# A change to a kernel

A Trainium2 kernel in raw Bass. Each change is traced through the code before it is run; then its result is given, and at the end why.

## The inputs

From the reference program:

~~~python
kernel_name = 'mk_metaformer_d2_conv_nchw256_64aa11'
~~~

The reference program's inputs, by name, type and shape:

~~~text
x: float32 [4, 256, 32, 32]
L0_conv_ln_g: float32 [256]
L0_conv_ln_b: float32 [256]
L0_conv_w_in: float32 [256, 1024]
L0_conv_w_conv: float32 [512, 1, 3, 3]
L0_conv_b_conv: float32 [512]
L0_conv_w_xproj: float32 [4, 48, 512]
L0_conv_w_dt: float32 [4, 512, 16]
L0_conv_b_dt: float32 [4, 512]
L0_conv_A_log: float32 [4, 512, 16]
L0_conv_Ds: float32 [4, 512]
L0_conv_onorm_g: float32 [512]
L0_conv_onorm_b: float32 [512]
L0_conv_w_out: float32 [512, 256]
L0_ffn_Wr: float32 [256, 8]
L0_ffn_br: float32 [8]
L0_ffn_W1: float32 [8, 256, 256]
L0_ffn_b1: float32 [8, 256]
L0_ffn_g1: float32 [8, 256]
L0_ffn_be1: float32 [8, 256]
L0_ffn_m1: float32 [8, 256]
L0_ffn_v1: float32 [8, 256]
L0_ffn_W2: float32 [8, 256, 256]
L0_ffn_b2: float32 [8, 256]
L0_ffn_g2: float32 [8, 256]
L0_ffn_be2: float32 [8, 256]
L0_ffn_m2: float32 [8, 256]
L0_ffn_v2: float32 [8, 256]
L0_ffn_Wo: float32 [8, 256, 256]
L0_ffn_bo: float32 [8, 256]
L1_ffn_router_w: float32 [8, 256]
L1_ffn_w1: float32 [8, 682, 256]
L1_ffn_w2: float32 [8, 256, 682]
L1_ffn_w3: float32 [8, 682, 256]
~~~

## The kernel

This version passes the check below. Parts that the changes do not touch are left out, as marked.

~~~python
import concourse.bass as bass
from concourse import mybir
from contextlib import ExitStack
F32 = mybir.dt.float32
BF16 = mybir.dt.bfloat16
ALU = mybir.AluOpType
ACT = mybir.ActivationFunctionType
AX_X = mybir.AxisListType.X
P = 128
B, C, H, W = 4, 256, 32, 32
L = H * W
DI = 2 * C
DB = DI // P
NST = 16
NE = 8
# ... lines 16 to 27 stand in the diff
        def ps(name, shape):
            return ctx.enter_context(nc.psum_tensor("fr_" + name, shape, F32))
        def sem(name):
# ... lines 31 to 327 stand in the diff
    IMG = 16
    NG = B * IMG
    NK = NG // DB
    NU = NG * NST
    TB = L // P
# ... lines 333 to 337 left out
    DT_AT, DELTA_AT, TURN_AT, XP_AT, BT_AT, TAB_AT, TAB_SPAN = 1, 6, 10, (3, 6), 12, 3, 25
    with ExitStack() as ctx:
        numbers = []
        def sb(name, shape, dt=F32):
            return ctx.enter_context(nc.sbuf_tensor("sc_" + name, shape, dt))
        def ps(name, shape):
            return ctx.enter_context(nc.psum_tensor("sc_" + name, shape, F32))
        def sem(name):
            s = ctx.enter_context(nc.semaphore("sc_" + name))
            numbers.append(s.num)
            return s
        src = sb("src", [P, SRC, L])
        yacc = sb("yacc", [P, TB, DI])
        wx = sb("wx", [P, 4, DB, ROWS])
        wdt = sb("wdt", [ROWS, 4, DI])
# ... lines 353 to 357 left out
        ident = sb("ident", [P, P])
# ... lines 359 to 372 left out
        s_w, s_yst, s_cst, s_aexp = sem("weights_in"), sem("y_stored"), sem("consts"), sem("a_exp")
        s_out, s_back = sem("half_sum_out"), sem("half_sum_turned")
# ... lines 375 to 405 left out
        def halves(ap):
            return ap.rearrange("p (h l) -> p h l", h=2)
# ... lines 408 to 597 left out
        def _(act):
# ... lines 599 to 625 left out
            def softplus(g):
                _, k, c = info(g)
                bias = bdt[:, k, c:c + 1]
# ... lines 629 to 747 left out
        def _(dve):
# ... lines 749 to 755 left out
            op.then_inc(s_cst, 1)
            def scan(U):
# ... lines 758 to 772 left out
                dve.tensor_tensor_scan(ordered(out), ordered(decay), ordered(inputs), 0.0,
                                       ALU.mult, ALU.add).then_inc(s_h, 1)
            def outputs(U):
# ... lines 776 to 779 left out
                dve.tensor_tensor(hc[:, U % HCS, :], tile("x", U), crow[:, U % CRING, :], ALU.mult).then_inc(s_hv, 1)
            def drain(g):
# ... lines 782 to 791 left out
                dve.tensor_tensor(out, yps[:], out, ALU.add).then_inc(s_drd, 1)
# ... lines 793 to 801 left out
def mix_stage(nc, ysum_d, sz_d, xu_d, on_d, wout_d, ident, wr_d, br_d, x1, tn, w0, w0t):
    CB = C // P
    TB = L // P
    VT = 2 * DB
    with ExitStack() as ctx:
        def sb(name, shape, dt=F32):
            return ctx.enter_context(nc.sbuf_tensor("mx_" + name, shape, dt))
        def ps(name, shape):
            return ctx.enter_context(nc.psum_tensor("mx_" + name, shape, F32))
        def sem(name):
            return ctx.enter_context(nc.semaphore("mx_" + name))
# ... lines 813 to 819 stand in the diff
        bsu = sb("bsu", [P, TB, 6])
        mv = sb("mv", [P, 2, TB, 2])
        sd = sb("sd", [P, 2, TB])
        rs = sb("rs", [P, 2, TB])
        ong = sb("ong", [P, DB, 2])
# ... lines 825 to 827 left out
        ones = sb("ones", [1, P])
        eps = sb("eps", [P, 1])
# ... lines 830 to 833 left out
        tps = ps("tps", [P, 2, L // 2])
        outp = ps("outp", [P, TB, C])
        tbp = ps("tbp", [P, 2, L // 2])
        s_w, s_sz, s_xu, s_cst = sem("weights_in"), sem("sz_in"), sem("xu_in"), sem("consts")
        s_y = [sem(f"y_in{k}") for k in range(2)]
        s_bst, s_mv, s_sda, s_rsa = [sem("gate_" + n) for n in ("stats", "meanvar", "dev", "rdev")]
        s_yn, s_yt, s_yb, s_yg = sem("gate_normed"), sem("gate_turned"), sem("gate_affine"), sem("gated")
        s_out, s_x1 = sem("projected"), sem("x1")
        s_bsu, s_mw, s_sdb, s_rsb, s_tnt = [sem("tok_" + n) for n in ("stats", "meanvar", "dev", "rdev", "normed")]
        s_tb, s_tn = sem("tn_turned"), sem("tn")
        s_fs, s_lg, s_sm, s_ex, s_wt = sem("feat"), sem("logits"), sem("softmax"), sem("exp"), sem("w0t_psum")
        s_w0t = sem("w0t")
        def halves(ap):
            return ap.rearrange("p (h l) -> p h l", h=2)
        def lgp(t):
            return outp[:, 0, t * NE:(t + 1) * NE]
        def part(ap, v):
# ... lines 851 to 853 left out
        def _(sp):
# ... lines 855 to 857 left out
            for dst, s in ((ong, on_d), (wout, wout_d), (wr, wr_d), (br, br_d)):
                sp.dma_start(dst[:], s).then_inc(s_w, 16)
            sp.dma_start(sz[:], sz_d[0]).then_inc(s_sz, 16)
            sp.dma_start(xu[:], xu_d[0]).then_inc(s_xu, 16)
            y_in(1)
            for i in range(1, B):
# ... lines 864 to 867 left out
                sp.dma_start(sz[:], sz_d[i]).then_inc(s_sz, 16)
                sp.wait_ge(s_out, TB * i)
                sp.dma_start(xu[:], xu_d[i]).then_inc(s_xu, 16)
        @block.tensor
        def _(pe):
            def turns(i):
                for v in range(VT):
# ... lines 875 to 878 left out
                    for t in range(TB // 2):
                        mm = pe.transpose(tps[:, v % 2, t * P:(t + 1) * P],
                                          y[:, i % 2, h * (TB // 2) + t, c * P:(c + 1) * P], ident[:])
                    mm.then_inc(s_yt, 1)
            def project(i):
                pe.wait_ge(s_xu, 16 * i + 16)
                for t in range(TB):
                    if t % (TB // 2) == 0:
                        pe.wait_ge(s_yg, VT * i + DB * (t // (TB // 2) + 1))
                    if i > 0:
                        pe.wait_ge(s_x1, TB // 2 * (i - 1) + t // 2 + 1)
# ... lines 890 to 899 stand in the diff
                    c, h = u // 2, u % 2
                    if 2 * CB * i + u >= 2:
                        pe.wait_ge(s_tn, 2 * CB * i + u - 1)
                    for t in range(TB // 2):
                        mm = pe.transpose(tbp[:, u % 2, t * P:(t + 1) * P],
                                          tnt[:, h * (TB // 2) + t, c * P:(c + 1) * P], ident[:])
                    mm.then_inc(s_tb, 1)
            pe.wait_ge(s_w, 16 * 4)
            for i in range(B):
                turns(i)
                if i > 0:
                    turn_back(i - 1)
                project(i)
            turn_back(B - 1)
            pe.wait_ge(s_cst, 2)
            pe.wait_ge(s_fs, 4)
            for t in range(TB):
# ... lines 917 to 919 left out
                mm = pe.matmul(lgp(t), ones[0:1, :], br[:], start=False, stop=True)
            mm.then_inc(s_lg, 1)
            pe.wait_ge(s_sm, 5)
            for t in range(TB):
                mm = pe.transpose(tps[0:NE, t // 4, t % 4 * P:(t % 4 + 1) * P], w0[:, t, :], ident[:])
            mm.then_inc(s_wt, 1)
        @block.scalar
        def _(act):
            def deviation(i):
                act.wait_ge(s_mv, i + 1)
                act.activation(sd[:, 0, :], mv[:, 0, :, 1], ACT.Sqrt, bias=eps[:]).then_inc(s_sda, 1)
            def affine(i):
                if i > 0:
                    act.wait_ge(s_yg, VT * i)
                for v in range(VT):
                    c = v % DB
                    act.wait_ge(s_yt, VT * i + v + 1)
                    act.activation(part(ya, v), tps[:, v % 2, :], ACT.Identity, scale=ong[:, c, 0:1],
                                   bias=ong[:, c, 1:2]).then_inc(s_yb, 1)
            def residual(i):
                for t in range(0, TB, 2):
                    act.wait_ge(s_out, TB * i + t + 2)
                    act.activation(x1[:, i * TB + t:i * TB + t + 2, :], outp[:, t:t + 2, :], ACT.Copy).then_inc(s_x1, 1)
                act.wait_ge(s_mw, i + 1)
                act.activation(sd[:, 1, :], mv[:, 1, :, 1], ACT.Sqrt, bias=eps[:]).then_inc(s_sdb, 1)
            act.wait_ge(s_cst, 2)
            act.wait_ge(s_w, 16 * 4)
# ... lines 947 to 955 left out
            act.activation(w0t[:], tps[0:NE].rearrange("p a b -> p (a b)"), ACT.Copy).then_inc(s_w0t, 1)
# ... lines 957 to 968 left out
        def _(dve):
            def stats(i):
                dve.wait_ge(s_y[i % 2], 16 * (i // 2) + 16)
                if i > 0:
                    dve.wait_ge(s_sda, i)
                for t in range(TB):
                    op = dve.bn_stats(bst[:, t, :], y[:, i % 2, t, :])
                op.then_inc(s_bst, 1)
                dve.wait_ge(s_bst, i + 1)
                for t in range(TB):
                    op = dve.bn_aggr(mv[:, 0, t, :], bst[:, t, :])
                op.then_inc(s_mv, 1)
            def normalise(i):
                dve.wait_ge(s_sda, i + 1)
                dve.reciprocal(rs[:, 0, :], sd[:, 0, :]).then_inc(s_rsa, 1)
                dve.wait_ge(s_rsa, i + 1)
                for t in range(TB):
                    dve.tensor_scalar(y[:, i % 2, t, :], y[:, i % 2, t, :], mv[:, 0, t, 0:1], rs[:, 0, t:t + 1],
                                      ALU.subtract, ALU.mult).then_inc(s_yn, 1)
# ... lines 988 to 1006 left out
            def turned(i):
                for u in range(2 * CB):
                    c, h = u // 2, u % 2
                    dve.wait_ge(s_tb, 2 * CB * i + u + 1)
                    dve.tensor_copy(tn[:, c, i * L + h * (L // 2):i * L + (h + 1) * (L // 2)],
                                    tbp[:, u % 2, :]).then_inc(s_tn, 1)
# ... lines 1013 to 1048 left out
def soft_stage(nc, w1_d, w2_d, wo_d, bn_d, bo_d, tn, x1, w0, w0t, cleared_d, x2_d):
    CB = C // P
# ... lines 1051 to 1057 left out
    with ExitStack() as ctx:
        def sb(name, shape, dt=F32):
            return ctx.enter_context(nc.sbuf_tensor("so_" + name, shape, dt))
        def ps(name, shape):
            return ctx.enter_context(nc.psum_tensor("so_" + name, shape, F32))
        def sem(name):
            return ctx.enter_context(nc.semaphore("so_" + name))
# ... lines 1065 to 1071 left out
        eps = sb("eps", [P, 1])
# ... lines 1073 to 1086 left out
        s_w, s_eps, s_bn, s_sd = sem("weights_in"), sem("eps"), sem("bn_step"), sem("bn_dev")
# ... lines 1088 to 1293 left out
    CB = C // P
    TB = L // P
    HB = TB // 2
    with ExitStack() as ctx:
        def sb(name, shape, dt=F32):
            return ctx.enter_context(nc.sbuf_tensor("dc_" + name, shape, dt))
        def ps(name, shape):
            return ctx.enter_context(nc.psum_tensor("dc_" + name, shape, F32))
        def sem(name):
            return ctx.enter_context(nc.semaphore("dc_" + name))
# ... lines 1304 to 1312 left out
        bst = sb("bst", [P, 2, TB, 6])
        mv = sb("mv", [P, 2, TB, 2])
        sd = sb("sd", [P, 2, TB])
        rs = sb("rs", [P, 2, TB])
        nm = sb("nm", [P, 2, TB])
        eps = sb("eps", [P, 2])
# ... lines 1319 to 1327 left out
        s_w, s_cst = sem("weights_in"), sem("consts")
        s_st, s_mv, s_sd, s_rs, s_nm = [[sem(f"norm{r}_{n}") for r in range(2)] for n in
                                       ("stats", "meanvar", "dev", "rdev", "shift")]
# ... lines 1331 to 1336 left out
        def turned(rows, w):
            return rows.rearrange("(h t w) c -> w h t c", h=H, w=4)[w]
# ... lines 1339 to 1343 left out
            def x_in(i):
                for w in range(4):
                    sp.dma_start(xw[w * W:(w + 1) * W, i % 2], turned(x2_d[i], w)).then_inc(s_xw[i % 2], 16)
# ... lines 1347 to 1405 left out
            def deviation(i, r):
                act.wait_ge(s_mv[r], i + 1)
                act.activation(sd[:, r, :], mv[:, r, :, 1], ACT.Sqrt, bias=eps[:, r:r + 1]).then_inc(s_sd[r], 1)
            def normalise(i):
                act.wait_ge(s_nm[0], i + 1)
                for t in range(TB):
                    if i > 0 and t % HB == 0:
                        act.wait_ge(s_wp, 2 * (i - 1) + t // HB + 1)
                    act.activation(v[:, t, :], x1[:, i * TB + t, :], ACT.Identity, scale=rs[:, 0, t:t + 1],
                                   bias=nm[:, 0, t:t + 1]).then_inc(s_v, 1)
# ... lines 1416 to 1542 left out
SLOT_TILE = 256
# ... lines 1544 to 1547 left out
    TB, FULL = TOKEN_BLOCKS, B * L // SLOT_TILE
    with ExitStack() as ctx:
        def sb(name, shape, dt=F32):
            return ctx.enter_context(nc.sbuf_tensor("di_" + name, shape, dt))
        def ps(name, shape):
            return ctx.enter_context(nc.psum_tensor("di_" + name, shape, F32))
        def sem(name):
            return ctx.enter_context(nc.semaphore("di_" + name))
        table = sb("table", [P, FULL + TILES + 1])
        upper = sb("upper", [P, P])
        ones = sb("ones", [P, P])
# ... lines 1559 to 1571 left out
        before = ps("before", [P, TB, NE])
# ... lines 1573 to 1602 left out
            def spread(ap, dim, shape):
                return ap.unsqueeze(dim).to_broadcast(shape)
# ... lines 1605 to 1646 left out
    CB = C // P
# ... lines 1648 to 1659 left out
        def sb(name, shape, dt=F32):
            return ctx.enter_context(nc.sbuf_tensor("mo_" + name, shape, dt))
        def ps(name, shape):
            return ctx.enter_context(nc.psum_tensor("mo_" + name, shape, F32))
        def sem(name):
            return ctx.enter_context(nc.semaphore("mo_" + name))
# ... lines 1666 to 1671 left out
        xt = sb("xt", [P, 2, 2, CB, SLOT_TILE], F32R)
# ... lines 1673 to 1684 left out
        s_tp, s_xhi, s_xlo, s_up, s_a1 = [sem(n) for n in ("turned", "rows_hi", "rows_lo", "up_psum", "silu")]
# ... lines 1686 to 1743 left out
            def turn(t, j, r):
                pe.wait_ge(s_xr[j], 16 * r + 16)
                wait(pe, s_xlo, t)
                for c in range(CB):
                    for h in range(NB):
                        mm = pe.transpose(tp[:, c, h * P:(h + 1) * P], xr[j][:, h, c * P:(c + 1) * P], ident[:])
                mm.then_inc(s_tp, 1)
# ... lines 1751 to 1858 left out
def combine_stage(nc, ident, x1, slots, gsel, y_d, out_d):
    CB = C // P
    TB = L // P
    QB = TB // 2
    with ExitStack() as ctx:
        def sb(name, shape, dt=F32):
            return ctx.enter_context(nc.sbuf_tensor("co_" + name, shape, dt))
        def sem(name):
            return ctx.enter_context(nc.semaphore("co_" + name))
# ... lines 1868 to 1872 left out
        s_a0, s_acc, s_tp, s_xo = [sem(n) for n in ("first", "sum", "turned", "result")]
        s_out = [sem(f"stored{k}") for k in range(2)]
# ... lines 1875 to 1877 left out
        def _(sp):
            for b in range(B):
                sp.wait_ge(s_xo, 2 * b + 2)
                sp.dma_start(out_d[b].rearrange("(c p) l -> p c l", p=P), xo[:, b % 2]).then_inc(s_out[b % 2], 16)
            for k in range(2):
                sp.wait_ge(s_out[k], 16 * B // 2)
# ... lines 1884 to 1891 left out
        def _(pe):
            for q in range(2 * B):
                if q >= 2:
                    pe.wait_ge(s_xo, q - 1)
                for j in range(QB):
                    t = QB * q + j
                    pe.wait_ge(s_acc, t + 1)
                    for c in range(CB):
                        out = tp[:, q % 2, c, j * P:(j + 1) * P]
                        pe.matmul(out, x1[:, t, c * P:(c + 1) * P], ident[:], start=True, stop=False,
                                  is_transpose=True, skip_group_check=True)
                        mm = pe.matmul(out, acc[:, t % TB, c * P:(c + 1) * P], ident[:], start=False, stop=True,
                                       is_transpose=True, skip_group_check=True)
                mm.then_inc(s_tp, 1)
        @block.scalar
        def _(act):
            for t in range(TOKEN_BLOCKS):
# ... lines 1909 to 1911 left out
                act.activation(acc0[:, t % TB, :], y[:, t, 0, :], ACT.Copy, scale=gsel[:, 0, t:t + 1]).then_inc(s_a0, 1)
        @block.vector
        def _(dve):
            def result(q):
                b, h = q // 2, q % 2
                dve.wait_ge(s_tp, q + 1)
                if b >= 2:
                    dve.wait_ge(s_out[b % 2], 16 * (b // 2))
                dst = xo[:, b % 2].rearrange("p c (h w) -> p c w h", w=W)[:, :, h * (W // 2):(h + 1) * (W // 2), :]
                dve.tensor_copy(dst, tp[:, q % 2].rearrange("p c (w h) -> p c w h", h=H)).then_inc(s_xo, 1)
            for q in range(2 * B):
                for j in range(QB):
# ... lines 1924 to 1926 left out
                    if t >= TB:
                        dve.wait_ge(s_tp, (t - TB) // QB + 1)
                    dve.scalar_tensor_tensor(out=acc[:, t % TB, :], in0=y[:, t, 1, :], scalar=gsel[:, 1, t:t + 1],
                                             in1=acc0[:, t % TB, :], op0=ALU.mult, op1=ALU.add).then_inc(s_acc, 1)
                if q > 0:
# ... lines 1932 to 1939 stand in the diff
    rows_d = nc.dram_tensor("scratch_rows", [2, 2 * NST, L], F32, kind="Internal").ap()
    used = front_stage(nc, a["x"], a["w_in"], a["ln"], a["w_conv"], a["b_conv"], a["identity"], xu_d, xc_d, sz_d)
    with nc.Block() as block:
        @block.gpsimd
        def _(pool):
            pool.sem_clear(used)
    used = scan_stage(nc, xc_d, a["w_xproj"], a["w_dt"], a["b_dt"], a["A_log"], a["Ds"], a["identity"], rows_d, turn_d, ysum_d)
    sorted_d, y_d = [nc.dram_tensor(f"scratch_{n}", [TILES * SLOT_TILE, C], F32, kind="Internal").ap()
                     for n in ("sorted", "y")]
    x2_d, g_d = [nc.dram_tensor(f"scratch_{n}", [B, L, C], F32, kind="Internal").ap() for n in ("x2", "g")]
    with ExitStack() as ctx:
        def sb(name, shape, dt=F32, within=ctx):
            return within.enter_context(nc.sbuf_tensor("keep_" + name, shape, dt))
        T = B * L
        ident = sb("identity", [P, P])
        x1 = sb("residual", [P, TOKEN_BLOCKS, C])
        s_ident = ctx.enter_context(nc.semaphore("identity_in"))
        with nc.Block() as block:
            @block.sync
            def _(sp):
                sp.dma_start(ident[:], a["identity"]).then_inc(s_ident, 16)
# ... lines 1961 to 1964 left out
        with ExitStack() as layer0:
            tn = sb("normed", [P, C // P, T], within=layer0)
# ... lines 1967 to 1981 left out
def front_layout(x, w_in, ln_g, ln_b, w_conv, b_conv):
    import numpy as np
    xl = x.reshape(B, C // P, P, L).transpose(0, 2, 1, 3)
    win = w_in.reshape(C // P, P, 2 * DI).transpose(1, 0, 2)
    lng = np.stack([ln_g, ln_b], -1).reshape(C // P, P, 2).transpose(1, 0, 2)
    wcv = w_conv.reshape(DB, P, 9).transpose(1, 0, 2)
    bcv = b_conv.reshape(DB, P).T
# ... lines 1989 to 2038 left out
def kernel(**inputs):
# ... lines 2040 to 2043 left out
    conv = {k[8:]: t for k, t in v.items() if k.startswith("L0_conv_")}
# ... lines 2045 to 2069 left out
~~~

## The check

Each version is built for the chip and then run in the instruction-level simulator with its race detector on. The run must end, and the outputs must be finite and agree with the reference within bounds. A version can fail by a data race, a semaphore race, a deadlock, NaN or inf, wrong values, a read of memory that it has not written, or a refusal by the build. The simulator fills memory that was never written with NaN and refuses most reads of bytes that still belong to an earlier tile.

## Change 1, to the kernel above

~~~diff
--- before.py
+++ after.py
@@ -16,12 +16,21 @@
 R = C // 16
 def front_stage(nc, x_d, win_d, lng_d, wconv_d, bconv_d, ident_d, xu_d, xc_d, sz_d):
     CB = C // P
+    TB = L // P
     WP = W + 2
-    FREE = 16
-    PEB = 2
-    DVB = DB - PEB
-    XC = 2 * PEB + DVB
+    QT = 4
+    VX = 2 * DB
+    PEB = [1] * (B - 1) + [2]
+    DVMAX = DB - min(PEB)
+    FIRST = 11
+    E1, E2 = 1e-6, 1e-5
     numbers = []
+    def parts_to(i):
+        return sum(2 * n for n in PEB[:i])
+    def blocks_to(i):
+        return sum(DB - n for n in PEB[:i])
+    def taps_to(i):
+        return 9 * blocks_to(i)
     with ExitStack() as ctx:
         def sb(name, shape, dt=F32):
             return ctx.enter_context(nc.sbuf_tensor("fr_" + name, shape, dt))
@@ -31,297 +40,324 @@
             s = ctx.enter_context(nc.semaphore("fr_" + name))
             numbers.append(s.num)
             return s
-        x = sb("x", [P, CB, L])
-        xm = sb("xm", [P, CB, L])
-        sq = sb("sq", [P, CB, L])
-        u = sb("u", [P, CB, L])
-        xu = sb("xu", [P, CB, L])
+        x = sb("x", [P, 2, CB, L])
+        xt = sb("xt", [P, 2, TB, C])
+        xnt = sb("xnt", [P, TB, C])
+        xut = sb("xut", [P, TB, C])
         xn = sb("xn", [P, CB, L])
-        sd = sb("sd", [P, L // P])
-        rs = sb("rs", [P, L // P])
-        dg = sb("dg", [P, L // P, P])
+        bst = sb("bst", [P, TB, 6])
+        mv = sb("mv", [P, TB, 2])
+        sd = sb("sd", [P, 2, TB])
+        rs = sb("rs", [P, 2, TB])
+        nm = sb("nm", [P, 2, TB])
+        rs1 = sb("rs1", [P, TB])
         win = sb("win", [P, CB, 2 * DI])
         lng = sb("lng", [P, CB, 2])
         wcv = sb("wcv", [P, DB, 9])
         bcv = sb("bcv", [P, DB])
         ident = sb("ident", [P, P])
-        ones = sb("ones", [P, P])
-        mean = sb("mean", [P, P])
         eps = sb("eps", [P, 2])
-        dconv = sb("dconv", [P, PEB, 9, P])
-        xpad = sb("xpad", [P, DB, H + 2, WP])
-        cacc = sb("cacc", [P, DVB, L])
-        xco = sb("xco", [P, DB, L])
+        dconv = sb("dconv", [P, max(PEB), 9, P])
+        xpad = sb("xpad", [P, 2, DB, H + 2, WP])
+        cacc = sb("cacc", [P, DVMAX, L])
+        xco = sb("xco", [P, 2, DB, L])
         xct = sb("xct", [P, DB, L])
         sz = sb("sz", [P, DB, L])
-        stp = ps("stp", [P, 2, L // 2])
-        vap = ps("vap", [P, L // P])
-        xip = ps("xip", [P, L // 2])
+        xtp = ps("xtp", [P, 2, L // 2])
+        tbp = ps("tbp", [P, L // 2])
+        xip = ps("xip", [P, 2, L // 2])
         zp = ps("zp", [P, L // 2])
         cvp = ps("cvp", [P, 2, L // 2])
-        s_w, s_x, s_cst, s_dcv = sem("weights_in"), sem("x_in"), sem("consts"), sem("taps_built")
-        s_mean, s_xm, s_sq, s_var = sem("mean"), sem("centred"), sem("squared"), sem("var")
-        s_sd, s_rs, s_dg, s_rb, s_nrm = sem("dev"), sem("rdev"), sem("rdev_diag"), sem("rdev_bcast"), sem("normed")
-        s_xu, s_xust, s_xn = sem("xu"), sem("xu_stored"), sem("xn")
-        s_pxi, s_xi, s_pz, s_z, s_szst = (sem("xin_psum"), sem("xin"), sem("z_psum"), sem("z"), sem("sz_stored"))
-        s_pad = sem("border_zeroed")
-        s_tap = sem("taps")
-        s_pcv, s_xc, s_xcst = sem("conv_psum"), sem("xc"), sem("xc_stored")
-        s_xct, s_xtst = sem("xc_turned"), sem("xc_turned_stored")
+        s_w, s_id, s_cst, s_dcv, s_pad = sem("weights_in"), sem("ident_in"), sem("consts"), sem("taps_built"), sem("border_zeroed")
+        s_x = [sem(f"x_in{k}") for k in range(2)]
+        s_xtp, s_xt, s_bst, s_mv = sem("x_turn_psum"), sem("x_turned"), sem("stats"), sem("meanvar")
+        s_sd, s_rs, s_nm = sem("dev"), sem("rdev"), sem("shift")
+        s_xnt, s_tb, s_xn = sem("normed"), sem("turn_back_psum"), sem("xn")
+        s_xu, s_xust = sem("xu"), sem("xu_stored")
+        s_pxi, s_xi, s_pz, s_z, s_szst = sem("xin_psum"), sem("xin"), sem("z_psum"), sem("z"), sem("sz_stored")
+        s_tap, s_pcv = sem("taps"), sem("conv_psum")
+        s_xcp, s_xcd, s_xct = sem("xc_by_tensor"), sem("xc_by_taps"), sem("xc_turned")
+        s_xcst, s_xtst = sem("xc_stored"), sem("xc_turned_stored")
         def halves(ap):
             return ap.rearrange("p (h l) -> p h l", h=2)
         block = ctx.enter_context(nc.Block())
-        def rounds(eng, body):
-            body(0, True, False)
-            body(1, True, True)
-            with eng.Fori(2, B) as i:
-                body(i, True, True)
-            body(B, False, True)
         @block.sync
         def _(sp):
-            for dst, s in ((win, win_d), (lng, lng_d), (wcv, wconv_d), (bcv, bconv_d), (ident, ident_d)):
+            def x_in(i):
+                sp.dma_start(x[:, i % 2], x_d[i]).then_inc(s_x[i % 2], 16)
+            def conv_stored(i):
+                sp.wait_ge(s_xcp, parts_to(i + 1))
+                sp.wait_ge(s_xcd, blocks_to(i + 1))
+                sp.dma_start(xc_d[i, 0], xco[:, i % 2]).then_inc(s_xcst, 16)
+            def turned_stored(i):
+                sp.wait_ge(s_xct, DB * (i + 1))
+                sp.dma_start(xc_d[i, 1], xct[:]).then_inc(s_xtst, 16)
+            sp.dma_start(ident[:], ident_d).then_inc(s_id, 16)
+            x_in(0)
+            for dst, s in ((lng, lng_d), (wcv, wconv_d), (bcv, bconv_d), (win, win_d)):
                 sp.dma_start(dst[:], s).then_inc(s_w, 16)
-            sp.dma_start(x[:], x_d[0]).then_inc(s_x, 16)
-            def body(i, front, conv):
-                if front:
-                    sp.wait_ge(s_xu, i + 1)
-                    sp.dma_start(xu_d[i], xu[:]).then_inc(s_xust, 16)
-                    if not (isinstance(i, int) and i == B - 1):
-                        nxt = i + 1
-                        sp.dma_start(x[:], x_d[nxt]).then_inc(s_x, 16)
-                if conv:
-                    sp.wait_ge(s_xc, XC * i + FREE)
-                    sp.dma_start(xc_d[i - 1, 0], xco[:]).then_inc(s_xcst, 16)
-                    sp.wait_ge(s_xct, i)
-                    sp.dma_start(xc_d[i - 1, 1], xct[:]).then_inc(s_xtst, 16)
-                if front:
-                    sp.wait_ge(s_z, 2 * DB * i + 2 * DB + FREE)
-                    sp.dma_start(sz_d[i], sz[:]).then_inc(s_szst, 16)
-            body(0, True, False)
-            with sp.Fori(1, B - 1) as i:
-                body(i, True, True)
-            body(B - 1, True, True)
-            body(B, False, True)
+            x_in(1)
+            for i in range(B):
+                if i >= 2:
+                    turned_stored(i - 2)
+                if i + 2 < B:
+                    sp.wait_ge(s_xtp, QT * (i + 1))
+                    x_in(i + 2)
+                sp.wait_ge(s_xu, TB * (i + 1))
+                sp.dma_start(xu_d[i], xut[:]).then_inc(s_xust, 16)
+                sp.wait_ge(s_z, VX * (i + 1))
+                sp.dma_start(sz_d[i], sz[:]).then_inc(s_szst, 16)
+                if i >= 1:
+                    conv_stored(i - 1)
+            turned_stored(B - 2)
+            conv_stored(B - 1)
+            turned_stored(B - 1)
             sp.wait_ge(s_xust, 16 * B)
             sp.wait_ge(s_xcst, 16 * B)
             sp.wait_ge(s_xtst, 16 * B)
             sp.wait_ge(s_szst, 16 * B)
         @block.tensor
         def _(pe):
-            def means(i, r, t):
-                for h in range(2):
+            def turn(i, q):
+                n = QT * i + q
+                pe.wait_ge(s_x[i % 2], 16 * (i // 2 + 1))
+                if n >= 2:
+                    pe.wait_ge(s_xt, n - 1)
+                for t in range(2):
                     for c in range(CB):
-                        mm = pe.matmul(stp[:, h, :], mean[:], halves(t[:, c, :])[:, h, :],
-                                       start=(c == 0), stop=(c == CB - 1))
-                mm.then_inc(s_mean, 1)
-            def variances(i, r):
-                pe.wait_ge(s_sq, 2 * i + r + 1)
-                for t in range(L // P):
-                    for c in range(CB):
-                        mm = pe.matmul(vap[:, t:t + 1], sq[:, c, t * P:(t + 1) * P], mean[:, 0:1],
-                                       start=(c == 0), stop=(c == CB - 1))
-                mm.then_inc(s_var, 1)
-            def spread(i, r):
-                pe.wait_ge(s_dg, 2 * i + r + 1)
-                for t in range(L // P):
-                    mm = pe.matmul(stp[:, t // 4, t % 4 * P:(t % 4 + 1) * P], ones[:], dg[:, t, :],
-                                   start=True, stop=True)
-                mm.then_inc(s_rb, 1)
-            def project(i):
-                pe.wait_ge(s_xn, 2 * i + 2)
-                for v in range(2 * DB):
-                    d, h = v // 2, v % 2
-                    pe.wait_ge(s_xi, 2 * DB * i + v + FREE)
-                    for c in range(CB):
-                        mm = pe.matmul(xip[:], win[:, c, d * P:(d + 1) * P], halves(xn[:, c, :])[:, h, :],
-                                       start=(c == 0), stop=(c == CB - 1))
-                    mm.then_inc(s_pxi, 1)
-                    pe.wait_ge(s_z, 2 * DB * i + v + FREE)
-                    for c in range(CB):
-                        mm = pe.matmul(zp[:], win[:, c, DI + d * P:DI + (d + 1) * P], halves(xn[:, c, :])[:, h, :],
-                                       start=(c == 0), stop=(c == CB - 1))
-                    mm.then_inc(s_pz, 1)
-            def convolve(i, part):
+                        mm = pe.transpose(xtp[:, q % 2, t * C + c * P:t * C + (c + 1) * P],
+                                          x[:, i % 2, c, (2 * q + t) * P:(2 * q + t + 1) * P], ident[:])
+                mm.then_inc(s_xtp, 1)
+            def turn_back(i, u):
+                h, c = u // CB, u % CB
+                pe.wait_ge(s_xnt, TB * i + TB // 2 * (h + 1))
+                if QT * i + u > 0:
+                    pe.wait_ge(s_xn, QT * i + u)
+                for j in range(TB // 2):
+                    mm = pe.transpose(tbp[:, j * P:(j + 1) * P], xnt[:, TB // 2 * h + j, c * P:(c + 1) * P], ident[:])
+                mm.then_inc(s_tb, 1)
+            def project(i, v):
+                d, h = v // 2, v % 2
+                if d == 0:
+                    pe.wait_ge(s_xn, QT * i + CB * (h + 1))
+                if VX * i + v >= 2:
+                    pe.wait_ge(s_xi, VX * i + v - 1)
+                for c in range(CB):
+                    mm = pe.matmul(xip[:, v % 2, :], win[:, c, d * P:(d + 1) * P], halves(xn[:, c, :])[:, h, :],
+                                   start=(c == 0), stop=(c == CB - 1))
+                mm.then_inc(s_pxi, 1)
+                if VX * i + v >= 1:
+                    pe.wait_ge(s_z, VX * i + v)
+                for c in range(CB):
+                    mm = pe.matmul(zp[:], win[:, c, DI + d * P:DI + (d + 1) * P], halves(xn[:, c, :])[:, h, :],
+                                   start=(c == 0), stop=(c == CB - 1))
+                mm.then_inc(s_pz, 1)
+            def convolve(i, part, taps):
                 c, h = part // 2, part % 2
-                pe.wait_ge(s_xc, XC * (i - 1) + part - 1 - (DVB if part == 0 else 0) + FREE)
-                for t in range(9):
+                n = parts_to(i) + part
+                if taps[0] == 0:
+                    pe.wait_ge(s_xi, VX * i + 2 * c + 2)
+                    if n >= 2:
+                        pe.wait_ge(s_xcp, n - 1)
+                for t in taps:
                     r0 = t // 3 + h * (H // 2)
                     mm = pe.matmul(cvp[:, h, :], dconv[:, c, t, :],
-                                   xpad[:, c, r0:r0 + H // 2, t % 3:t % 3 + W], start=(t == 0), stop=(t == 8))
-                mm.then_inc(s_pcv, 1)
-            def body(i, front, conv):
-                if front:
-                    pe.wait_ge(s_x, 16 * i + 16)
-                    means(i, 0, x)
-                if conv:
-                    pe.wait_ge(s_xi, 2 * DB * i + FREE)
-                    convolve(i, 0)
-                if front:
-                    variances(i, 0)
-                if conv:
-                    convolve(i, 1)
-                if front:
-                    spread(i, 0)
-                if conv:
-                    convolve(i, 2)
-                if front:
-                    pe.wait_ge(s_nrm, 2 * i + 1)
-                    means(i, 1, u)
-                if conv:
-                    convolve(i, 3)
-                if front:
-                    variances(i, 1)
-                    spread(i, 1)
-                    project(i)
-            pe.wait_ge(s_w, 16 * 5)
-            pe.wait_ge(s_cst, 3)
-            pe.wait_ge(s_dcv, 1)
-            rounds(pe, body)
+                                   xpad[:, i % 2, c, r0:r0 + H // 2, t % 3:t % 3 + W], start=(t == 0), stop=(t == 8))
+                if taps[-1] == 8:
+                    mm.then_inc(s_pcv, 1)
+            pe.wait_ge(s_id, 16)
+            for q in range(QT):
+                turn(0, q)
+            for u in range(2 * CB):
+                turn_back(0, u)
+            pe.wait_ge(s_w, 16 * 4)
+            for i in range(B):
+                more = i + 1 < B
+                for v in range(VX):
+                    project(i, v)
+                    if more and v < 2:
+                        turn(i + 1, 2 * v)
+                        turn(i + 1, 2 * v + 1)
+                if i == 0:
+                    pe.wait_ge(s_dcv, 1)
+                convolve(i, 0, range(9))
+                if more:
+                    turn_back(i + 1, 0)
+                    for r in range(3):
+                        convolve(i, 1, range(3 * r, 3 * r + 3))
+                        turn_back(i + 1, r + 1)
+                else:
+                    for part in range(1, 2 * PEB[i]):
+                        convolve(i, part, range(9))
         @block.scalar
         def _(act):
-            act.sem_inc(s_z, FREE)
-            act.sem_inc(s_xc, FREE)
-            def square(i, r):
-                act.wait_ge(s_xm, 2 * i + r + 1)
-                act.activation(sq[:], xm[:], ACT.Square).then_inc(s_sq, 1)
-            def deviation(i, r):
-                act.wait_ge(s_var, 2 * i + r + 1)
-                act.activation(sd[:], vap[:], ACT.Sqrt, bias=eps[:, r:r + 1]).then_inc(s_sd, 1)
-            def gate(i):
-                if not (isinstance(i, int) and i == 0):
+            def turned(i, q):
+                act.wait_ge(s_xtp, QT * i + q + 1)
+                act.activation(xt[:, i % 2, 2 * q:2 * q + 2, :], xtp[:, q % 2, :].rearrange("p (t c) -> p t c", c=C),
+                               ACT.Copy).then_inc(s_xt, 1)
+            def deviation(i):
+                act.wait_ge(s_mv, i + 1)
+                act.activation(sd[:, 0, :], mv[:, :, 1], ACT.Sqrt, bias=eps[:, 0:1])
+                act.activation(sd[:, 1, :], mv[:, :, 1], ACT.Sqrt, bias=eps[:, 1:2], scale=1.0 + E2).then_inc(s_sd, 1)
+            def normalise(i, lo, hi):
+                for t in range(lo, hi):
+                    if t == 0:
+                        act.wait_ge(s_nm, 2 * i + 1)
+                        if i > 0:
+                            act.wait_ge(s_tb, QT * i)
+                    act.activation(xnt[:, t, :], xt[:, i % 2, t, :], ACT.Identity, scale=rs[:, 1, t:t + 1],
+                                   bias=nm[:, 1, t:t + 1]).then_inc(s_xnt, 1)
+            def plus_normed(i):
+                act.wait_ge(s_nm, 2 * i + 2)
+                if i > 0:
+                    act.wait_ge(s_xust, 16 * i)
+                for t in range(TB):
+                    act.activation(xut[:, t, :], xt[:, i % 2, t, :], ACT.Identity, scale=rs1[:, t:t + 1],
+                                   bias=nm[:, 0, t:t + 1]).then_inc(s_xu, 1)
+            def affine(i, u):
+                h, c = u // CB, u % CB
+                act.wait_ge(s_tb, QT * i + u + 1)
+                act.activation(halves(xn[:, c, :])[:, h, :], tbp[:], ACT.Identity, scale=lng[:, c, 0:1],
+                               bias=lng[:, c, 1:2]).then_inc(s_xn, 1)
+            def gate(i, v):
+                if v == 0 and i > 0:
                     act.wait_ge(s_szst, 16 * i)
-                for v in range(2 * DB):
-                    act.wait_ge(s_pz, 2 * DB * i + v + 1)
-                    act.activation(halves(sz[:, v // 2, :])[:, v % 2, :], zp[:], ACT.Silu).then_inc(s_z, 1)
+                act.wait_ge(s_pz, VX * i + v + 1)
+                act.activation(halves(sz[:, v // 2, :])[:, v % 2, :], zp[:], ACT.Silu).then_inc(s_z, 1)
             def conv_out(i, part):
                 c, h = part // 2, part % 2
-                if part == 0 and not (isinstance(i, int) and i == 1):
+                if part == 0 and i >= 2:
                     act.wait_ge(s_xcst, 16 * (i - 1))
-                    act.wait_ge(s_xct, i - 1)
-                act.wait_ge(s_pcv, 2 * PEB * (i - 1) + part + 1)
-                act.activation(halves(xco[:, c, :])[:, h, :], cvp[:, h, :], ACT.Silu,
-                               bias=bcv[:, c:c + 1]).then_inc(s_xc, 1)
+                    act.wait_ge(s_xct, DB * (i - 1))
+                act.wait_ge(s_pcv, parts_to(i) + part + 1)
+                act.activation(halves(xco[:, i % 2, c, :])[:, h, :], cvp[:, h, :], ACT.Silu,
+                               bias=bcv[:, c:c + 1]).then_inc(s_xcp, 1)
             def taps_out(i):
-                for k in range(DVB):
-                    c = PEB + k
-                    act.wait_ge(s_tap, 9 * DVB * (i - 1) + 8 * DVB + k + 1)
-                    act.activation(xco[:, c, :], cacc[:, k, :], ACT.Silu, bias=bcv[:, c:c + 1]).then_inc(s_xc, 1)
-            def turn(i):
-                act.wait_ge(s_xc, XC * i + FREE)
-                if not (isinstance(i, int) and i == 1):
-                    act.wait_ge(s_xtst, 16 * (i - 1))
-                for c in range(DB):
-                    op = act.activation(xct[:, c, :].rearrange("p (w h) -> p w h", h=H),
-                                        xco[:, c, :].rearrange("p (h w) -> p w h", w=W), ACT.Copy)
-                op.then_inc(s_xct, 1)
-            def body(i, front, conv):
-                if front:
-                    square(i, 0)
-                if conv:
-                    conv_out(i, 0)
-                if front:
-                    deviation(i, 0)
-                if conv:
+                nb = DB - PEB[i]
+                for k in range(nb):
+                    c = PEB[i] + k
+                    act.wait_ge(s_tap, taps_to(i) + 8 * nb + k + 1)
+                    act.activation(xco[:, i % 2, c, :], cacc[:, k, :], ACT.Silu, bias=bcv[:, c:c + 1]).then_inc(s_xcd, 1)
+            def turn_out(i, c):
+                if c == 0:
+                    act.wait_ge(s_xcp, parts_to(i + 1))
+                    if i > 0:
+                        act.wait_ge(s_xtst, 16 * i)
+                if c == PEB[i]:
+                    act.wait_ge(s_xcd, blocks_to(i + 1))
+                act.activation(xct[:, c, :].rearrange("p (w h) -> p w h", h=H),
+                               xco[:, i % 2, c, :].rearrange("p (h w) -> p w h", w=W), ACT.Copy).then_inc(s_xct, 1)
+            act.wait_ge(s_cst, 1)
+            for q in range(QT):
+                turned(0, q)
+            deviation(0)
+            normalise(0, 0, TB)
+            act.wait_ge(s_w, 16 * 4)
+            for u in range(2 * CB):
+                affine(0, u)
+            plus_normed(0)
+            for i in range(B):
+                more = i + 1 < B
+                for v in range(VX):
+                    gate(i, v)
+                    if more and v < 2:
+                        turned(i + 1, 2 * v)
+                        turned(i + 1, 2 * v + 1)
+                    if more and v == 3:
+                        deviation(i + 1)
+                    if i >= 2 and v < DB:
+                        turn_out(i - 2, v)
+                    if more and v >= 5:
+                        normalise(i + 1, 3 * (v - 5), min(TB, 3 * (v - 4)))
+                if i > 0:
+                    taps_out(i - 1)
+                if more:
+                    plus_normed(i + 1)
+                conv_out(i, 0)
+                if more:
+                    for u in range(2 * CB):
+                        affine(i + 1, u)
                     conv_out(i, 1)
-                    conv_out(i, 2)
-                if front:
-                    square(i, 1)
-                if conv:
-                    conv_out(i, 3)
-                if front:
-                    deviation(i, 1)
-                if conv:
-                    taps_out(i)
-                if front:
-                    gate(i)
-                if conv:
-                    turn(i)
-            act.wait_ge(s_w, 16 * 5)
-            act.wait_ge(s_cst, 3)
-            rounds(act, body)
+            for c in range(DB):
+                turn_out(B - 2, c)
+            for part in range(1, 2 * PEB[B - 1]):
+                conv_out(B - 1, part)
+            taps_out(B - 1)
+            for c in range(DB):
+                turn_out(B - 1, c)
         @block.gpsimd
         def _(pool):
-            pool.memset(ones[:], 1.0).then_inc(s_cst, 1)
-            pool.memset(mean[:], 1.0 / C).then_inc(s_cst, 1)
-            pool.memset(eps[:, 0:1], 1e-6)
-            pool.memset(eps[:, 1:2], 1e-5).then_inc(s_cst, 1)
-            def body(i):
-                if not isinstance(i, int):
-                    pool.wait_ge(s_xust, 16 * i)
-                pool.wait_ge(s_nrm, 2 * i + 1)
-                pool.tensor_tensor(xu[:], x[:], u[:], ALU.add).then_inc(s_xu, 1)
-            body(0)
-            with pool.Fori(1, B) as i:
-                body(i)
+            pool.memset(eps[:, 0:1], E1)
+            pool.memset(eps[:, 1:2], E1 * E2).then_inc(s_cst, 1)
+            for k in range(2):
+                pool.memset(xpad[:, k], 0.0).then_inc(s_pad, 1)
         @block.vector
         def _(dve):
-            dve.sem_inc(s_xi, FREE)
-            def centre(i, r, t):
-                dve.wait_ge(s_mean, 2 * i + r + 1)
-                for c in range(CB):
-                    op = dve.tensor_tensor(halves(xm[:, c, :]), halves(t[:, c, :]), stp[:], ALU.subtract)
-                op.then_inc(s_xm, 1)
-            def rdev(i, r):
-                dve.wait_ge(s_sd, 2 * i + r + 1)
+            def stats(i):
+                for t in range(TB):
+                    if t % 2 == 0:
+                        dve.wait_ge(s_xt, QT * i + t // 2 + 1)
+                    op = dve.bn_stats(bst[:, t, :], xt[:, i % 2, t, :])
+                op.then_inc(s_bst, 1)
+                dve.wait_ge(s_bst, i + 1)
+                if i > 0:
+                    dve.wait_ge(s_sd, i)
+                for t in range(TB):
+                    op = dve.bn_aggr(mv[:, t, :], bst[:, t, :])
+                op.then_inc(s_mv, 1)
+            def scales(i):
+                dve.wait_ge(s_sd, i + 1)
+                if i > 0:
+                    dve.wait_ge(s_xnt, TB * i)
+                    dve.wait_ge(s_xu, TB * i)
                 dve.reciprocal(rs[:], sd[:]).then_inc(s_rs, 1)
-                dve.wait_ge(s_rs, 2 * i + r + 1)
-                for t in range(L // P):
-                    op = dve.tensor_scalar(dg[:, t, :], ident[:], rs[:, t:t + 1], None, ALU.mult)
-                op.then_inc(s_dg, 1)
-            def scale(i, r, t):
-                dve.wait_ge(s_rb, 2 * i + r + 1)
-                for c in range(CB):
-                    op = dve.tensor_tensor(halves(t[:, c, :]), halves(xm[:, c, :]), stp[:], ALU.mult)
-                op.then_inc(s_nrm, 1)
+                dve.wait_ge(s_rs, i + 1)
+                dve.scalar_tensor_tensor(out=nm[:], in0=mv[:, :, 0].unsqueeze(1).to_broadcast([P, 2, TB]), scalar=-1.0,
+                                         in1=rs[:], op0=ALU.mult, op1=ALU.mult).then_inc(s_nm, 1)
+                dve.tensor_scalar(rs1[:], rs[:, 0, :], 1.0, None, ALU.add).then_inc(s_nm, 1)
             def taps(i, lo, hi):
-                for t in range(lo, hi):
-                    for k in range(DVB):
-                        shifted = xpad[:, PEB + k, t // 3:t // 3 + H, t % 3:t % 3 + W]
-                        sums = cacc[:, k, :].rearrange("p (a b) -> p a b", b=W)
-                        tap = wcv[:, PEB + k, t:t + 1]
-                        if t == 0:
-                            if k == 0:
-                                dve.wait_ge(s_xi, 2 * DB * i + FREE)
-                                dve.wait_ge(s_xc, XC * (i - 1) + FREE)
-                            op = dve.tensor_scalar(sums, shifted, tap, None, ALU.mult)
-                        else:
-                            dve.wait_ge(s_tap, 9 * DVB * (i - 1) + DVB * (t - 1) + k + 1)
-                            op = dve.scalar_tensor_tensor(out=sums, in0=shifted, scalar=tap, in1=sums,
-                                                          op0=ALU.mult, op1=ALU.add)
-                        op.then_inc(s_tap, 1)
-            def body(i, front, conv):
-                if not front:
-                    taps(i, 0, 9)
-                    return
-                centre(i, 0, x)
-                if conv:
-                    taps(i, 0, 3)
-                rdev(i, 0)
-                scale(i, 0, u)
-                if conv:
-                    taps(i, 3, 4)
-                centre(i, 1, u)
-                if conv:
-                    taps(i, 4, 9)
-                rdev(i, 1)
-                scale(i, 1, xn)
-                dve.wait_ge(s_nrm, 2 * i + 2)
-                for c in range(CB):
-                    dve.tensor_scalar(xn[:, c, :], xn[:, c, :], lng[:, c, 0:1], lng[:, c, 1:2],
-                                      ALU.mult, ALU.add).then_inc(s_xn, 1)
-                for v in range(2 * DB):
-                    d, h = v // 2, v % 2
-                    dve.wait_ge(s_pxi, 2 * DB * i + v + 1)
-                    dve.tensor_copy(xpad[:, d, 1 + h * (H // 2):1 + (h + 1) * (H // 2), 1:1 + W],
-                                    xip[:].rearrange("p (a b) -> p a b", b=W)).then_inc(s_xi, 1)
-            dve.memset(xpad[:], 0.0).then_inc(s_pad, 1)
-            dve.wait_ge(s_w, 16 * 5)
-            for c in range(PEB):
+                nb = DB - PEB[i]
+                for n in range(lo, min(hi, 9 * nb)):
+                    t, k = n // nb, n % nb
+                    shifted = xpad[:, i % 2, PEB[i] + k, t // 3:t // 3 + H, t % 3:t % 3 + W]
+                    sums = cacc[:, k, :].rearrange("p (a b) -> p a b", b=W)
+                    tap = wcv[:, PEB[i] + k, t:t + 1]
+                    if t == 0:
+                        if k == 0:
+                            dve.wait_ge(s_xi, VX * (i + 1))
+                        if i > 0:
+                            dve.wait_ge(s_xcd, min(blocks_to(i), blocks_to(i - 1) + k + 1))
+                        op = dve.tensor_scalar(sums, shifted, tap, None, ALU.mult)
+                    else:
+                        dve.wait_ge(s_tap, taps_to(i) + nb * (t - 1) + k + 1)
+                        op = dve.scalar_tensor_tensor(out=sums, in0=shifted, scalar=tap, in1=sums,
+                                                      op0=ALU.mult, op1=ALU.add)
+                    op.then_inc(s_tap, 1)
+            def xin(i, v):
+                d, h = v // 2, v % 2
+                dve.wait_ge(s_pxi, VX * i + v + 1)
+                dve.tensor_copy(xpad[:, i % 2, d, 1 + h * (H // 2):1 + (h + 1) * (H // 2), 1:1 + W],
+                                xip[:, v % 2, :].rearrange("p (a b) -> p a b", b=W)).then_inc(s_xi, 1)
+            stats(0)
+            scales(0)
+            dve.wait_ge(s_w, 16 * 4)
+            dve.wait_ge(s_id, 16)
+            for c in range(max(PEB)):
                 for t in range(9):
                     op = dve.tensor_scalar(dconv[:, c, t, :], ident[:], wcv[:, c, t:t + 1], None, ALU.mult)
             op.then_inc(s_dcv, 1)
-            dve.wait_ge(s_pad, 1)
-            rounds(dve, body)
+            dve.wait_ge(s_pad, 2)
+            for i in range(B):
+                more = i + 1 < B
+                for v in range(VX):
+                    xin(i, v)
+                    if more and v == 2:
+                        stats(i + 1)
+                    if more and v == 4:
+                        scales(i + 1)
+                    if i > 0:
+                        taps(i - 1, FIRST + 2 * v, FIRST + 2 * v + 2)
+                taps(i, 0, FIRST if more else 9 * DB)
     return range(min(numbers), max(numbers) + 1)
 def scan_stage(nc, xc_d, wx_d, wdt_d, bdt_d, alog_d, ds_d, ident_d, rows_d, turn_d, ysum_d):
     KORDER = (0, 2, 1, 3)
@@ -813,7 +849,7 @@
         y = sb("y", [P, 2, TB, DI])
         ya = sb("ya", [P, DB, L])
         sz = sb("sz", [P, DB, L])
-        xu = sb("xu", [P, CB, L])
+        xu = sb("xu", [P, TB, C])
         yg = sb("yg", [P, DB, L])
         tnt = sb("tnt", [P, TB, C])
         bst = sb("bst", [P, TB, 6])
@@ -890,10 +926,8 @@
                     for k in range(DB):
                         pe.matmul(outp[:, t, :], yg[:, k, t * P:(t + 1) * P], wout[:, k, :],
                                   start=(k == 0), stop=False, skip_group_check=True)
-                    for c in range(CB):
-                        mm = pe.matmul(outp[:, t, c * P:(c + 1) * P], xu[:, c, t * P:(t + 1) * P], ident[:],
-                                       start=False, stop=True, is_transpose=True, skip_group_check=True)
-                    mm.then_inc(s_out, 1)
+                    pe.matmul(outp[:, t, :], ident[:], xu[:, t, :], start=False, stop=True,
+                              skip_group_check=True).then_inc(s_out, 1)
             def turn_back(i):
                 pe.wait_ge(s_tnt, TB * (i + 1))
                 for u in range(2 * CB):
@@ -1932,8 +1966,8 @@
                     result(q - 1)
             result(2 * B - 1)
 def whole_program(nc, a, out_d):
-    xu_d, sz_d = [nc.dram_tensor(f"scratch_{n}", [B, P, k, L], F32, kind="Internal").ap()
-                  for n, k in (("xu", C // P), ("sz", DB))]
+    xu_d = nc.dram_tensor("scratch_xu", [B, P, L // P, C], F32, kind="Internal").ap()
+    sz_d = nc.dram_tensor("scratch_sz", [B, P, DB, L], F32, kind="Internal").ap()
     xc_d = nc.dram_tensor("scratch_xc", [B, 2, P, DB, L], F32, kind="Internal").ap()
     ysum_d = nc.dram_tensor("scratch_ysum", [B, L, DI], F32, kind="Internal").ap()
     turn_d = nc.dram_tensor("scratch_turn", [L, DI], F32, kind="Internal").ap()
~~~

### Trace

1. The diff in order.
- Front constants: `PEB = [1,1,1,2]`, `FIRST = 11`, and the helpers `parts_to`, `blocks_to`, `taps_to`.
- Front buffers: `x`, `xt`, `xpad` and `xco` are doubled. `xnt`, `xut`, `nm` and `rs1` are new. PSUM holds `xtp`, `tbp`, `xip`, `zp`, `cvp`.
- Semaphores are renamed. `s_x` is one per parity; `s_xust`, `s_xcst`, `s_xtst`, `s_szst` are single.
- The sync, tensor, scalar, gpsimd and vector programs are rewritten, and all but gpsimd are unrolled over i = 0..3.
- Mix: `xu` becomes `[P, TB, C]`, and an identity matmul replaces the transposes.
- `xu_d` becomes `[B, P, L // P, C]`.

2. Space. Large SBUF tensors per partition: x, xt, xct, sz at 16384 each = 65536; xnt, xut, xn, win at 8192 each = 32768; xco 32768; xpad 2·4·34·34·4 = 36992; cacc 12288; dconv 9216; ident 512. With 664 bytes of small tensors the total is 190744, below about 208 KiB. PSUM: 2+1+2+1+2 = 8 banks, exactly full.

3. Arithmetic. The first normalisation has rs0 = 1/sqrt(v+E1). The second multiplies by 1/sqrt(v/(v+E1)+E2), so the product is 1/sqrt(v(1+E2)+E1·E2). That matches `scale=1.0 + E2` with `bias=eps[:, 1:2]` = E1·E2. `xut` = x(1+rs0) − mean·rs0, which is x plus the first normed value. Both agree with the removed code.

4. Start-up. Does the prologue close a cycle? PE `turn(0,q)` at n=2,3 waits `s_xt` 1,2; ACT `turned(0,q)` needs only `s_xtp` q+1 and `s_cst` 1 from the pool. DVE `stats(0)` waits `s_xt` 1..4, ACT `deviation(0)` waits `s_mv` 1, and `scales(0)` raises `s_nm` to 2. `turn_back(0,u)` waits `s_xnt` 4 or 8 and `s_xn` u, met by `affine(0,u-1)`. It runs through.

5. Trip i=0. PE `turn(1,2)` has n=6 and waits `s_xt` 5, from `turned(1,0)` after `gate(0,0)`. DVE `stats(1)` after `xin(0,2)` waits up to `s_xt` 8; PE reaches `turn(1,3)` before `project(0,2)`. `scales(1)` after `xin(0,4)` needs `s_sd` 2, from ACT after `gate(0,3)`; `project(0,3)` needs only `s_xi` 2. `normalise(1,0,3)` waits `s_nm` 3 and `s_tb` 4. `turn_back(1,0)` needs `s_xnt` 12 and `s_xn` 4, and ACT performs `conv_out(0,0)` then `affine(1,0)`, matching PE's alternation. No cycle.

6. Taps. For i=0, nb=3: 11 taps follow the projection, then 2 on each of eight v in the next trip, so 11+16 = 27. `taps_out(0)` waits `s_tap` 25, 26, 27. For i=3, nb=2: the t=0 waits are `s_xcd` 7 and 8, the frees of cacc 0 and 1 by `taps_out(2)`. `s_tap` then ends at 81+18 = 99, and the ACT waits are 98 and 99.

7. `xpad` reuse. `xin(2,0)` writes slot 0, read by `convolve(0,...)`. It waits `s_pxi` 17, from `project(2,0)`, later on PE than both convolutions; matmuls complete in program order, as the Trainium skill's TensorE page states. The taps of image 0 end in the i=1 trip, and `taps(1,...)` at t=0 then waits `s_xcd` up to 3, which `taps_out(0)` raises only after `s_tap` 27. Closed.

8. `cvp` reuse. Global part n waits `s_xcp` n−1 for n≥2, and every `parts_to` value (0,2,4,6) is even, so n%2 equals h. The split group `range(3*r, 3*r+3)` starts only at t=0 and shares no bank with `tbp`. Closed.

9. Shared DMA semaphores. `s_x[k]`: `x_in(2)` waits `s_xtp` 4, and `turn(0,·)` had waited for the first load, so the increments are serial. `s_xust`: `plus_normed(i)` waits 16i before feeding store i. `s_szst`: `gate(i,0)` waits 16i. `s_xtst`: `turn_out(i,0)` waits 16i. Each keeps one store in flight.

10. `s_xcst`. Is it serial as well? The guard is `if part == 0 and i >= 2: act.wait_ge(s_xcst, 16 * (i - 1))`. Store 0 is issued at the end of SP trip 1 after `s_xcp` 2 and `s_xcd` 3. Store 1 is issued at the end of SP trip 2 after `s_xu` 24, `s_z` 24, `s_xcp` 4 and `s_xcd` 6. What produces those? `conv_out(1,·)` and `taps_out(1)` write `xco` slot 1 and have no `s_xcst` wait, since i=1 fails `i >= 2`. SP never waits `s_xcst` before its tail. `s_xct` 4 comes from `turn_out(0,·)`, which reads xco and says nothing of store 0.

11. So store 0 and store 1 may both be in flight. ACT then executes `conv_out(2,0)` with a wait for 16. Before it come `taps_out(1)` and `plus_normed(3)`, which waits `s_xust` 48, leaving time for SP to issue store 1. Could other waits prove store 0 finished? `s_xust` and `s_szst` count other transfers, and one DMA's completion does not order another's: the skill's DMA page says completion is not FIFO per issuing engine, and that two DMAs in flight sharing one semaphore can pass a threshold with the later one's early engine increments. Taken alone, the value 16 can be made of increments from both stores. The same holds at i=3: a wait for 32 while store 2, issued after `s_xcd` 9, may be in flight beside store 1.

12. The consequence in memory is that `conv_out(2,0)` overwrites `xco[:,0,0]` while store 0 could still be reading. The root is likely the ambiguous wait, since nothing orders store 1's increments after it.

13. Remaining ends. After the loop, SP does `turned_stored(2)`, `conv_stored(3)`, `turned_stored(3)`. ACT `turn_out(3,0)` waits `s_xtst` 48, issued already. No deadlock. The tail wait of 64 takes all four stores, so it is unambiguous.

14. Mix. `pe.matmul(outp[:, t, :], ident[:], xu[:, t, :], start=False)` adds identity times token rows, 256 columns within one bank, giving tokens by channels like the output. `xu_d` is written from `xut[:]` with the same shape. `s_out` still rises by one per t.

15. Weighing. Values, space and progress hold in the printed lines. The one open fault is `s_xcst`: stores of successive images share a semaphore with no wait between them, while `s_x` was split by parity. Whether the run shows it depends on how strictly the detector treats DMAs of one queue, but the forecast is a semaphore race at `conv_out(2,0)`.

Verdict before the run: it fails with a semaphore race (chance of passing: 32 in 100).

### Result

The version failed with a semaphore race.

~~~text
SemaphoreRace: SP (I-91) increments semaphore 129:fr_xc_stored from 32 to 48 and is not ordered after Activation (I-874)'s wait for it >= 32, which can be met by SP (I-82) (incremented it to 32) and also by this update: on hardware the wait may pass after either.
~~~

## Trying a fix

Steps 10 and 11 found this fault. Semaphore 129 is `s_xcst`: the wait for 32 is in `conv_out(3,0)`, I-82 is store 1 and I-91 is store 2. This repair keeps store 2 out of that count: the semaphore is split by slot, which changes the wait in `conv_out(2,0)` too.

~~~diff
--- before.py
+++ after.py
@@ -78,5 +78,5 @@
         s_tap, s_pcv = sem("taps"), sem("conv_psum")
         s_xcp, s_xcd, s_xct = sem("xc_by_tensor"), sem("xc_by_taps"), sem("xc_turned")
-        s_xcst, s_xtst = sem("xc_stored"), sem("xc_turned_stored")
+        s_xcst, s_xtst = [sem(f"xc_stored{k}") for k in range(2)], sem("xc_turned_stored")
         def halves(ap):
             return ap.rearrange("p (h l) -> p h l", h=2)
@@ -89,5 +89,5 @@
                 sp.wait_ge(s_xcp, parts_to(i + 1))
                 sp.wait_ge(s_xcd, blocks_to(i + 1))
-                sp.dma_start(xc_d[i, 0], xco[:, i % 2]).then_inc(s_xcst, 16)
+                sp.dma_start(xc_d[i, 0], xco[:, i % 2]).then_inc(s_xcst[i % 2], 16)
             def turned_stored(i):
                 sp.wait_ge(s_xct, DB * (i + 1))
@@ -114,5 +114,6 @@
             turned_stored(B - 1)
             sp.wait_ge(s_xust, 16 * B)
-            sp.wait_ge(s_xcst, 16 * B)
+            for k in range(2):
+                sp.wait_ge(s_xcst[k], 16 * B // 2)
             sp.wait_ge(s_xtst, 16 * B)
             sp.wait_ge(s_szst, 16 * B)
@@ -228,5 +229,5 @@
                 c, h = part // 2, part % 2
                 if part == 0 and i >= 2:
-                    act.wait_ge(s_xcst, 16 * (i - 1))
+                    act.wait_ge(s_xcst[i % 2], 16 * (i // 2))
                     act.wait_ge(s_xct, DB * (i - 1))
                 act.wait_ge(s_pcv, parts_to(i) + part + 1)
~~~

Images 2 and 3 each wait for 16 on their own slot's semaphore. The next store on that slot follows `s_xcp` increments made after the wait, so it is ordered. The tail takes 32 from each slot. One more semaphore joins the contiguous range that is cleared, and SBUF and PSUM stay as they were. The remaining risk is a second fault that the first one hid, in the new front or in the mix matmul; the other printed store waits look serial. Chance of passing: 88 in 100.

The patched version passed the check.

The run confirms the split: the reported race is gone and no second fault showed. It does not show chip behaviour, since the patched version was not run on a chip. The patch cures the fault and adds no order beyond the reuse waits; stores on different `xco` slots may still overlap. It gives up no part of the change and costs one more semaphore. No run tested the wait for image 2 apart from that for image 3.

## Why change 1 failed

A wait for a count is sound when an increment it did not count is ordered after the wait or after the increments it counted. Store 2 had neither order: its last gates on Activation are met by `taps_out(2)`, ahead of `conv_out(3,0)`. By the partial increments that step 11 takes from the Trainium skill's DMA page, `conv_out(3,0)` could overwrite `xco` slot 1 while store 1 reads it. That can harm a chip (not run).

The earlier kernel had one `xco` and waited for the previous image's store before refilling it, so one such store was in flight.

The trace in hindsight. The forecast of a semaphore race was right. Steps 10 and 11 decided it, and step 11 names the reported case, i=3. Step 15 is false in placing the race "at `conv_out(2,0)`": the reported wait is in `conv_out(3,0)`. Step 5 is false in "`project(0,3)` needs only `s_xi` 2": it also waits `s_z` 3, which `gate(0,2)` gives, so no cycle arises.

The message does not name the wait for 16. Taken alone it has the same ambiguity, but `plus_normed(3)` has first waited for `s_xust` 48, and that store of `xut` is issued on SP after store 0. Both transfers have 128 partitions, so each should use all 16 engines, and within one ring a later packet's write comes after an earlier packet's read. The full count then also covers store 0's reads of `xco`. Steps 11 and 12 are therefore too strong in ruling that proof out and in saying that store 0 "could still be reading", and the split was not needed at `conv_out(2,0)`. No such wait on a transfer issued after store 1 precedes `conv_out(3,0)`. The pass of the patched version supports the steps on values, space and progress in simulation only.

To carry over. When a change doubles a stored buffer and moves the reuse wait from one store back to two, check whether two of those DMAs can be in flight on one semaphore; if so, an intermediate threshold does not by itself identify which store has finished.
